# A change to a kernel

A Trainium2 kernel in raw Bass. Each change is traced through the code before it is run; then its result is given, and at the end why.

## The inputs

From the reference program:

~~~python
kernel_name = 'mk_cond_resid_d4_seqx_r4_0da226'
~~~

The reference program's inputs, by name, type and shape:

~~~text
x: float32 [2, 1024, 256]
cond_64: float32 [2, 64]
fside_16xSxS_0: float32 [16, 1024, 1024]
mask_BxS_bf1: bool [2, 1024]
mask_BxS_bk0: bool [2, 1024]
L0_cond_g_norm: float32 [256]
L0_cond_Wq: float32 [256, 1024]
L0_cond_Wkv: float32 [256, 128]
L0_cond_q_scale: float32 [64]
L0_cond_k_scale: float32 [64]
L0_cond_null_attn_bias: float32 [16]
L0_cond_w0: float32 [1, 256]
L0_cond_b0: float32 [256]
L0_cond_g0: float32 [256]
L0_cond_w1: float32 [256, 256]
L0_cond_b1: float32 [256]
L0_cond_g1: float32 [256]
L0_cond_w2: float32 [256, 16]
L0_cond_b2: float32 [16]
L0_cond_Wout: float32 [1024, 256]
L0_cond_g_out: float32 [256]
L1_cond_g_in: float32 [256]
L1_cond_null_attn_bias: float32 [16]
L1_cond_Wq: float32 [256, 1024]
L1_cond_Wkv: float32 [256, 128]
L1_cond_Wo: float32 [1024, 256]
L1_cond_g_out: float32 [256]
L2_cond_wt: float32 [8, 256]
L2_cond_wg: float32 [8, 64]
L2_cond_w_gate: float32 [8, 256, 128]
L2_cond_w_up: float32 [8, 256, 128]
L2_cond_w_down: float32 [8, 128, 256]
L2_cond_sw_gate: float32 [256, 256]
L2_cond_sw_up: float32 [256, 256]
L2_cond_sw_down: float32 [256, 256]
L3_cond_wt: float32 [8, 256]
L3_cond_wg: float32 [8, 64]
L3_cond_w_gate: float32 [8, 256, 128]
L3_cond_w_up: float32 [8, 256, 128]
L3_cond_w_down: float32 [8, 128, 256]
L3_cond_sw_gate: float32 [256, 256]
L3_cond_sw_up: float32 [256, 256]
L3_cond_sw_down: float32 [256, 256]
~~~

## The kernel

This version passes the check below. Parts that the changes do not touch are left out, as marked.

~~~python
import concourse.bass as bass
from concourse import mybir
from contextlib import ExitStack
F32 = mybir.dt.float32
F16 = mybir.dt.float16
I32 = mybir.dt.int32
U8 = mybir.dt.uint8
ALU = mybir.AluOpType
ACT = mybir.ActivationFunctionType
AX = mybir.AxisListType.X
P = 128
B, S, D = 2, 1024, 256
H, DH = 16, 64
# ... lines 14 to 16 left out
HU = 4
# ... lines 18 to 20 left out
UW = HU * DH
# ... lines 22 to 27 left out
WS = 256.0
# ... lines 29 to 32 left out
class Plan:
    def __init__(self):
# ... lines 35 to 37 left out
        for n in range(self.steps):
            self.first_group.append(len(self.groups))
            nk = self.tile(n) + 1
            first = nk if nk <= 2 else (nk + 1) // 2
            self.groups.append((n, 0, first))
            if first < nk:
                self.groups.append((n, first, nk - first))
# ... lines 45 to 57 left out
def model(nc, a, out):
    plan = Plan()
    N = plan.steps
    ctx = ExitStack()
    with ctx:
# ... lines 63 to 65 left out
            return ctx.enter_context(nc.psum_tensor(name, shape, F32))
        def sem(name):
            return ctx.enter_context(nc.semaphore(name))
        table = nc.dram_tensor("rel_table", (H, TAB), F32).ap()
        x = sb("x", [P, B * TILES, D])
        bias = sb("bias", [P, 2, HU, S])
        moe_w = sb("moe_w", [P, 7680])
        wq = [sb(f"wq{i}", [P, 2, KC, INNER], F16) for i in range(2)]
        wkv = [sb(f"wkv{i}", [P, 2, KC, 2 * DH], F16) for i in range(2)]
        wo = [sb(f"wo{i}", [P, 2, INNER // P, D], F16) for i in range(2)]
        stage = sb("stage", [P, 2, 2048])
        k_a = [sb(f"k_a{i}", [P, B, S], F16) for i in range(2)]
        k_b = [sb(f"k_b{i}", [P, B, S], F16) for i in range(2)]
        v_s = [sb(f"v_s{i}", [P, B * TILES, 2, DH], F16) for i in range(2)]
# ... lines 80 to 85 stand in the diff
        xt = sb("xt", [P, 2, 2, B, KC, P], F16)
        xn = sb("xn", [P, B, D])
        st6 = sb("st6", [P, B, 6])
        mv = sb("mv", [P, B, 2])
        rstd = sb("rstd", [P, B])
        k_d = sb("k_d", [P, B, 2 * DH])
        k_sq = sb("k_sq", [P, B, DH])
        k_ss = sb("k_ss", [P, B])
        k_r = sb("k_r", [P, B])
        biased = sb("biased", [P, 2, S])
        probs = sb("probs", [P, 2, S])
        p_hi = sb("p_hi", [P, 4, 4 * P], F16)
        p_lo = sb("p_lo", [P, 4, 4 * P], F16)
# ... lines 99 to 108 left out
        o_16 = sb("o_16", [P, 2, UW], F16)
        ot = sb("ot", [P, 2, UW // P, P], F16)
        ident16 = sb("ident16", [P, P], F16)
# ... lines 112 to 123 left out
        w_nk = [sb(f"w_nk{i}", [P, 2, KC, H], F16) for i in range(2)]
# ... lines 125 to 156 left out
        xr = moe_w[:, 7168:7680].bitcast(F16).rearrange("p (a b c n) -> p a b c n", a=2, b=B, c=KC)
# ... lines 158 to 160 left out
        wt_s = sb("wt_s", [P, 2, 2, KC, E], F16)
# ... lines 162 to 175 left out
        moe_h = [moe_w[:, :].bitcast(F16),
                 bias[:, :, :, :].rearrange("p a h n -> p (a h n)")[:, 0:7680].bitcast(F16)]
        def moe_view(layer, hl, off, n):
            base = 2 * off_base[off]
            size = off_size[off]
            return moe_h[layer][:, base + hl * size: base + hl * size + n]
        sizes = {"gate": 2048, "up": 2048, "down": 2048, "sgate": 512, "sup": 512, "sdown": 512}
        off_base, off_size, at = {}, {}, 0
        for name, size in sizes.items():
            off_base[name], off_size[name] = at, size
            at += size
        sc = [pb(f"sc{i}", [P, S]) for i in range(2)]
        tp = [pb(f"tp{i}", [P, 512]) for i in range(2)]
        op = pb("op", [P, 512])
# ... lines 190 to 195 stand in the diff
            return sum(by_dma(i) for i in range(u + 1))
        def pe_turns(u):
            return u + 1 - dma_turns(u)
        def halves_last(u):
            return sum(not halves_first(i) for i in range(u))
        def outputs_read(eng, u):
            if by_dma(u):
                eng.wait_ge(s_turn, 16 * dma_turns(u))
            else:
                eng.wait_ge(s["ot"], pe_turns(u))
        def heads(t, e):
            return t.rearrange("p (c e q) -> p e c q", e=2, q=P)[:, e]
        def null_of(u):
            if u < NU // 2:
                return neg_null[:, u % 4, :]
            T, at_ = divmod(u, UNITS)
            return null_t[:, T % 2, at_ % B, at_ // B * HU:(at_ // B + 1) * HU]
        def free_banks(n):
            return 0 <= n < N - 4 and all(plan.tile(i) < TILES // 2 for i in range(n + 1, n + 4))
        def banks(n):
            if free_banks(n):
                return sc[1][:, 512:1024] if n % HU == 0 else aux, sc[n % 2][:, 512:1024]
            return aux, tp[0] if n < 0 else aux
        def sems(part, names):
            return {name: sem(part + "_" + name) for name in names.split()}
        setup = sems("setup", """mhalf ident ident16 rel place ones penalty big nss nrinv
                    mt gt cb lg lgh half vec var root u tanh h pt t mm mid stats rstd n tanh2 h2
                    pad tab""")
# ... lines 224 to 230 stand in the diff
        job_done = sem("job_done")
        dve_chain = sem("dve_chain")
        pool_chain = sem("pool_chain")
# ... lines 234 to 239 stand in the diff
        def bcast(ap, n):
            return bass.AP(ap.tensor, ap.offset, [[0, P], [1, n]])
        def turned(t):
            dims = [list(d) for d in t.ap]
            step_, n_ = dims[-1]
            dims[-1] = [-step_, n_]
            return bass.AP(t.tensor, t.offset + (n_ - 1) * step_, dims)
        def flat(t):
            names_ = {3: "p a b -> p (a b)", 4: "p a b c -> p (a b c)"}
            return t.rearrange(names_[len(t.shape)]) if len(t.shape) > 2 else t
        jobs = []
        for i, pre in ((0, "L0_cond_"), (1, "L1_cond_")):
            w_o = a[pre + ("Wout" if i == 0 else "Wo")]
# ... lines 253 to 296 left out
            T, at_ = divmod(u, UNITS)
            return T * (UNITS - B) + max(0, at_ - B + 1)
        def load_job(eng, jn):
            if jn >= 2:
                eng.wait_ge(job_done, job_end[jn - 2])
            if jn in (3, 6):
                eng.wait_ge(s["wnk"], jn // 3)
            for src, at_, (c, n_) in jobs[jn][0]:
                eng.dma_start(stage[:, jn % 2, at_:at_ + c * n_].rearrange("p (c n) -> p c n", c=c),
                              src).then_inc(s_stage[jn % 2], 16)
        def turn_outputs(eng, u):
            if not by_dma(u):
                return
            eng.wait_ge(s["o_n"], u + 1)
# ... lines 311 to 316 stand in the diff
            if r == 0:
                eng.wait_ge(setup["pad"], 1)
            eng.wait_ge(setup["tab"], r + 1)
            eng.dma_start(table[:, c0:c0 + w], tab[:, c0:c0 + w]).then_inc(table_in, 16)
        def load_bias(eng, g):
            step, hg = g // HG, g % HG
            layer, t = step // TILES, step % TILES
            w = P * (t + 1)
            if g >= 2:
                eng.wait_ge(s["biased"], UNITS // HG * HU * (g - 1))
            if layer == 0:
                if g % (2 * HG) == 0:
                    eng.wait_ge(table_in, 16 * (g // (2 * HG) + 1))
                src = bass.AP(table.tensor, hg * HU * TAB + (TILES - 1 - t) * P, [[1, P], [TAB, HU], [1, w]])
# ... lines 331 to 333 left out
            eng.dma_start(bias[:, g % 2, :, 0:w], src).then_inc(s_bias[g % 2], 16)
        HEAD_LOADS = 5
        LATE_LOADS = 3
        NU = N // HU
        U0 = NU // 2
# ... lines 339 to 358 left out
        def _(sp):
            x_in = a["x"].rearrange("b (t p) n -> p b t n", p=P)
            x_sb = x[:, :, :].rearrange("p (b t) n -> p b t n", b=B)
            sp.dma_start(cond_n, a["cond_64"]).then_inc(s_in["moe"], 16)
            for i, pre in ((0, "L2_cond_"), (1, "L3_cond_")):
                sp.dma_start(wt_n[:, i, :], a[pre + "wt"]).then_inc(s_in["moe"], 16)
                sp.dma_start(wg_n[:, i, :], a[pre + "wg"]).then_inc(s_in["moe"], 16)
            sp.dma_start(x_sb[:, :, 0, :], x_in[:, :, 0, :]).then_inc(s_in["x"], 16)
            load_job(sp, 0)
            sp.dma_start(w1_sb[:, :, :], a["L0_cond_w1"].rearrange("(k p) n -> p k n", p=P)).then_inc(s_in["w1"], 16)
            load_job(sp, 1)
            sp.dma_start(w2_sb[:, :, :], a["L0_cond_w2"].rearrange("(k p) n -> p k n", p=P)).then_inc(s_in["w2"], 16)
            sp.dma_start(b2_sb[:, :], a["L0_cond_b2"].rearrange("(h a) -> h a", a=1)).then_inc(s_in["w2"], 16)
            for i, v in enumerate(("mask_BxS_bf1", "mask_BxS_bk0")):
                mk = a[v]
                sp.dma_start(mask_words[DH:P, i, :], bass.AP(mk.tensor, mk.offset, [[0, DH], [1, B * S // 4]]))\
                    .then_inc(s_in["mask"], 16)
            sp.wait_ge(s_stage[1], 16)
            sp.dma_start(g_out[0][:, :], bcast(a["L0_cond_g_out"], D)).then_inc(s_in["late"], 16)
            sp.dma_start(g_out[1][:, :], bcast(a["L1_cond_g_out"], D)).then_inc(s_in["late"], 16)
            sp.dma_start(null_b[1][:, :], bcast(a["L1_cond_null_attn_bias"], H)).then_inc(s_in["late"], 16)
            for b in range(B):
                sp.dma_start(x_sb[:, b, 1:TILES, :], x_in[:, b, 1:TILES, :]).then_inc(s_in["x1"], 16)
            load_job(sp, 2)
            write_table(sp, 0)
            load_bias(sp, 0)
            load_bias(sp, 1)
            n_jobs = 3
# ... lines 387 to 400 stand in the diff
            for ch in range(CHUNKS):
                for half in range(2):
                    sp.wait_ge(f["y"], CHUNK * EB * (CHUNKS + ch + 1) - 2 * (1 - half))
                    bt, t0 = divmod(ch * CHUNK + 2 * half, TILES)
                    sp.dma_start(out[bt, t0 * P:(t0 + 2) * P, :].rearrange("(t p) n -> p t n", p=P),
                                 x[:, ch * CHUNK + 2 * half:ch * CHUNK + 2 * half + 2, :]).then_inc(f["out"], 16)
            sp.wait_ge(f["out"], 2 * 16 * CHUNKS)
        @block.gpsimd
        def _(pool):
            gp = nc.gpsimd
            chain = [0]
            def link(ins):
                chain[0] += 1
# ... lines 414 to 427 left out
            gp.memset(q_b[DH:P, :, :], BIG).then_inc(setup["big"], 1)
# ... lines 429 to 438 left out
            def low_half(n):
                jn, hi, lo, at_, w, gain, gc = pieces[n]
                pool.wait_ge(setup["half"], (2, 4 if at_ % INNER < UW else 6, 7 + at_ // 1024)[jn])
                gp.tensor_tensor(lo, stage[:, jn % 2, at_:at_ + w], hi, ALU.subtract).then_inc(job_done, 1)
            def piece(n):
# ... lines 444 to 446 left out
                if gain is None:
                    link(gp.tensor_scalar(src, src, WS, 1.0, ALU.mult, ALU.mult))
                else:
                    link(gp.tensor_scalar(src, src, g_in[gain][:, gc:gc + 1], WS, ALU.mult, ALU.mult))
                link(gp.tensor_copy(hi, src))
                gp.tensor_tensor(lo, src, hi, ALU.subtract).then_inc(job_done, 1)
            split = [0]
            def split_to(n):
                while split[0] < n:
                    piece(split[0])
                    split[0] += 1
            def lo_of(en):
                pool.wait_ge(f["h_hi"], en + 1)
# ... lines 460 to 467 stand in the diff
                    low_half(split[0])
                    split[0] += 1
            pool.wait_ge(setup["mhalf"], 1)
            for n in range(FIRST, LAST):
                m, k = divmod(n, HU)
                if n == -15:
                    rel_root()
                    low_to(job_end[0])
                if n == -13:
                    pool.wait_ge(s_in["head"], 16 * HEAD_LOADS)
                    pool.wait_ge(s_in["mask"], 2 * 16)
                    pool.wait_ge(job_done, split[0])
                    pool.wait_ge(setup["root"], 2)
# ... lines 481 to 493 left out
                if k == 1 and 1 <= m <= NU:
# ... lines 495 to 501 left out
                    if halves_first(u):
# ... lines 503 to 505 left out
                        last = gp.tensor_tensor(o_16[:, 1, :], o_f, o_16[:, 0, :], ALU.subtract)
                    last.then_inc(s["o_n"], 1)
                if k == 2 and 0 <= m + 3 < U0:
# ... lines 509 to 513 left out
                    link(gp.tensor_scalar(q_r2[:, u % 2, :], q_r2[:, u % 2, :], 1e12 / WS, 1.0, ALU.min, ALU.mult))
                    pool.wait_ge(s["q_na"], u + 1)
                    q_h = q_n[:, u % 2, :].rearrange("p (h d) -> p h d", h=HU)
# ... lines 517 to 529 left out
                if k == 3 and 0 <= m < NU:
                    u = m
                    pool.wait_ge(s["probs"], HU * (u + 1))
                    gp.tensor_tensor(d_null[:, :], neg_max[:, u % 2, :], null_of(u), ALU.subtract)\
                        .then_inc(s["d_null"], 1)
                    if m + 2 < NU:
# ... lines 536 to 546 left out
                if k == 3 and 0 <= m + 2 < U0:
# ... lines 548 to 552 left out
                    gp.tensor_tensor(null_of(u), null_of(u), null_b[0][:, hs], ALU.subtract).then_inc(s["null"], 1)
                for T in range(STEPS):
                    n0 = T * STEP_N
                    if n == n0 - 17:
                        pool.wait_ge(s["x_st"], T + 1)
                        link(gp.tensor_scalar(rstd[:, :], mv[:, :, 1], EPS, 0.0, ALU.add, ALU.add))
                        gp.tensor_tensor(rstd[:, :], rstd[:, :], mhalf[:, 0:B], ALU.pow).then_inc(s["x_rs"], 1)
                    if n == n0 - 11 and T < TILES:
                        pool.wait_ge(s["kv_act"], kv_acts(T))
                        link(gp.tensor_tensor(k_r[:, :], k_ss[:, :], mhalf[:, 0:B], ALU.pow))
                        gp.tensor_scalar(k_r[:, :], k_r[:, :], 1e12 / WS, 1.0, ALU.min, ALU.mult)\
                            .then_inc(s["kv_r"], 1)
                    if n == n0 - 9 and T < TILES:
                        pool.wait_ge(s["kv_d"], T + 1)
                        gp.tensor_copy(k_d[:, :, DH:2 * DH], k_d[:, :, 0:DH]).then_inc(s["k_dup"], 1)
                if k == 0 and 2 <= m <= NU + 1 and (m - 2) % UNITS >= B:
# ... lines 569 to 597 left out
                if k == 1 and job_end[2] <= split[0] < job_end[9]\
# ... lines 599 to 605 left out
                    if split[0] == job_end[8]:
                        pool.wait_ge(s["q_proj"], U0)
# ... lines 608 to 615 left out
        def _(act):
            ac = nc.scalar
# ... lines 618 to 627 left out
            def table_tanh(r):
                act.wait_ge(setup["root"], 1 if r == 0 else 2)
                act.wait_ge(setup["u"], 2 * r + 2)
                for i in range(2):
                    k_ = TILES - 2 - 2 * r + i
                    ac.activation(re[:, i, :], rh[:, i, :], ACT.Tanh, scale=rel_rs[:, k_:k_ + 1])\
                        .then_inc(setup["tanh"], 1)
            def table_turned(r, bank):
                act.wait_ge(setup["pt"], 2 * r + 1)
                ac.activation(rht.rearrange("p c k n -> p (c k n)"), bank, ACT.Copy).then_inc(setup["t"], 1)
            def table_tanh2(r, bank):
# ... lines 639 to 641 left out
                for kc in range(KC):
                    ac.activation(turned_re[:, kc, :], bank[:, kc * 2 * P:(kc + 1) * 2 * P], ACT.Tanh,
                                  scale=g1_c[:, kc:kc + 1]).then_inc(setup["tanh2"], 1)
            halves = [0]
            def weight_half(jn, kc, per, c0, c1):
# ... lines 647 to 649 left out
                ac.activation(src, src, ACT.Copy, scale=g_ws[:, kc:kc + 1]).then_inc(act_chain, 1)
                halves[0] += 1
                act.wait_ge(act_chain, halves[0])
                ac.activation(dst, src, ACT.Copy).then_inc(setup["half"], 1)
            def out_half(c):
                act.wait_ge(s_stage[0], stage_value[2])
                src = stage[:, 0, c * 1024:(c + 1) * 1024]
                ac.activation(src, src, ACT.Copy, scale=WS).then_inc(act_chain, 1)
                halves[0] += 1
                act.wait_ge(act_chain, halves[0])
                ac.activation(flat(wo[0][:, 0])[:, c * 1024:(c + 1) * 1024], src, ACT.Copy).then_inc(setup["half"], 1)
# ... lines 661 to 663 left out
            def x_hi(cn):
                for kc, bank in enumerate(first_banks(cn)):
                    act.wait_ge(f["xt"], KC * cn + kc + 1)
                    if cn >= 2 and kc == 0:
                        act.wait_ge(f["gu"], EB * (cn - 1))
                    ac.activation(mx_hi[:, cn % 2, kc, :], bank, ACT.Copy).then_inc(f["xt_hi"], 1)
            def gate_exp(cn):
                act.wait_ge(f["shifted"], cn + 1)
                ac.activation(gl[1][:, :, :], gl[0][:, :, :], ACT.Exp).then_inc(f["exp"], 1)
            def tenth(en):
# ... lines 674 to 676 left out
                ac.activation(g_t, sc[en % 2][:, 0:512], ACT.Copy, scale=0.01 / WS).then_inc(f["tenth"], 1)
            def half(en):
# ... lines 679 to 681 left out
                ac.activation(h_hi[:, en % 4, :], h_f[:, en % 2, :], ACT.Copy).then_inc(f["h_hi"], 1)
            for n in range(FIRST, LAST):
# ... lines 684 to 688 left out
                if n == -12:
                    for c0, c1 in ((0, UW), (UW, INNER)):
# ... lines 691 to 697 left out
                first, second = banks(n)
                i = n + 1
                if 0 <= i < N:
# ... lines 701 to 708 left out
                        act.wait_ge(s["denom"], u - 1)
                    ac.activation(probs[:, i % 2, 0:w], biased[:, i % 2, 0:w], ACT.Exp,
                                  bias=neg_max[:, u % 2, i % HU:i % HU + 1], scale=-1.0,
                                  accum_out=rows[:, u % 2, i % HU:i % HU + 1]).then_inc(s["probs"], 1)
                if k == 0 and 0 <= m - 2 < NU:
                    u = m - 2
                    act.wait_ge(s["y"], u + 1)
                    if u % UNITS < B:
                        if u >= UNITS:
                            act.wait_ge(s["x_new"], (u // UNITS - 1) * B + u % B + 1)
                        dst = y_acc[:, u % B, :]
                    else:
                        if y_adds(u) >= 2:
# ... lines 722 to 728 stand in the diff
                        act.wait_ge(s["scores"], HU * (u - 1))
                    for e in range(2):
                        ac.activation(heads(q_b[0:DH, u % 2, :], e),
                                      first[e * DH:(e + 1) * DH, 0:UW].rearrange("p (c q) -> p c q", q=P), ACT.Copy)\
                            .then_inc(s["q_hi"], 1)
                if k == 1 and 0 <= m + 3 < NU:
                    u = m + 3
                    act.wait_ge(s["q_proj"], u + 1)
                    if u < U0:
                        if u >= 1:
# ... lines 739 to 746 stand in the diff
                        layer, t = divmod(T, TILES)
                        if n == n0 - 15:
                            act.wait_ge(s["xt"], T + 1)
                            if T >= 2:
                                act.wait_ge(s["q_proj"], UNITS * (T - 1))
                            ac.activation(xt[:, T % 2, 0, :, :, :].rearrange("p b c n -> p (b c n)"), second[:, :], ACT.Copy)\
                                .then_inc(s["xt_hi"], 1)
                            if layer == 0:
                                if T >= 1:
                                    act.wait_ge(s["q_proj"], UNITS * T)
                                ac.activation(xr[:, 0, :, :, :].rearrange("p b c n -> p (b c) n"),
                                              turned(second.rearrange("p (c n) -> p c n", n=P)), ACT.Copy)\
                                    .then_inc(s["xr_hi"], 1)
                        if n == n0 - 11:
                            act.wait_ge(s["kv"], T + 1)
                            if T >= 1:
                                act.wait_ge(s["kt"], T)
                            kv_ps = second[:, 0:B * 2 * DH].rearrange("p (b n) -> p b n", b=B)
                            if layer == 0:
                                for bt in range(B):
                                    ac.activation(k_sq[:, bt, :], kv_ps[:, bt, 0:DH], ACT.Square,
                                                  accum_out=k_ss[:, bt:bt + 1]).then_inc(s["kv_act"], 1)
                                    ac.activation(k_d[:, bt, 0:DH], kv_ps[:, bt, 0:DH], ACT.Copy).then_inc(s["kv_act"], 1)
                            else:
                                for i_ in range(2):
                                    ac.activation(k_d[:, :, i_ * DH:(i_ + 1) * DH], kv_ps[:, :, 0:DH], ACT.Copy,
                                                  scale=1.0 / WS).then_inc(s["kv_act"], 1)
                            ac.activation(v_s[layer][:, t::TILES, 0, :], kv_ps[:, :, DH:2 * DH], ACT.Copy, scale=1.0 / WS)\
                                .then_inc(s["kv_act"], 1)
                        if n == n0 - 7:
                            act.wait_ge(s["kt"], T + 1)
                            ac.activation(k_a[layer][:, :, t * P:(t + 1) * P],
                                          second[:, 0:B * P].rearrange("p (b n) -> p b n", b=B), ACT.Copy)\
                                .then_inc(s["k_hi"], 1)
                    if k == 2 and 0 <= m - 1 < NU and not by_dma(m - 1):
                        u = m - 1
                        act.wait_ge(s["ot"], pe_turns(u))
                        if halves_first(u):
                            o_t = second.bitcast(F16)[:, 0:2 * UW].rearrange("p (c q) -> p c q", q=P)
                            ac.activation(ot[:, :, :, :].rearrange("p h c q -> p (h c) q"),
                                          turned(o_t) if u < U0 else o_t, ACT.Copy).then_inc(s["ot_in"], 1)
                        else:
                            o_t = second[:, 0:UW].rearrange("p (c q) -> p c q", q=P)
                            ac.activation(ot[:, 0, :, :], turned(o_t) if u < U0 else o_t, ACT.Copy)\
# ... lines 791 to 799 left out
                for j in range(max(1, len(now))):
                    if j < len(now):
# ... lines 802 to 806 left out
                        ac.activation(p_hi[:, gi % 4, 0:nb * P], tp[gi % 2][:, 0:nb * P], ACT.Copy)\
# ... lines 808 to 810 left out
                if k == 3 and 0 <= m < NU:
# ... lines 812 to 815 left out
                    ac.activation(p_null[:, :], d_null[:, :], ACT.Exp).then_inc(s["p_null"], 1)
# ... lines 817 to 835 left out
        def _(dve):
# ... lines 837 to 842 left out
            def table_vectors():
# ... lines 844 to 851 left out
                for i in range(2):
                    last = ve.tensor_scalar(rvec[:, i, :], rvec[:, i, :], r_mv[:, i, 0:1], 0.5, ALU.subtract, ALU.mult)
                link(last)
                link(ve.tensor_tensor_reduce(out=junk, in0=rvec[:, 0, :], in1=rvec[:, 1, :], scale=8.0 / D, scalar=0.0,
# ... lines 856 to 884 left out
            def table_scale(r):
                dve.wait_ge(setup["rstd"], r + 1)
                for i in range(2):
                    last = ve.tensor_scalar(rh[:, i, :], rh[:, i, :], r_mv[:, i, 0:1], r_rs[:, i:i + 1],
                                            ALU.subtract, ALU.mult)
# ... lines 890 to 900 left out
            def row_gains(src):
                dve.wait_ge(setup["gt"], 1)
                ve.tensor_scalar(g_ws[:, :], src[:, 0:KC], WS, None, ALU.mult)
# ... lines 904 to 909 left out
            def x_lo(cn, kc):
                bank = first_banks(cn)[kc]
                dve.wait_ge(f["xt_hi"], KC * cn + kc + 1)
                ve.tensor_tensor(mx_lo[:, cn % 2, kc, :], bank, mx_hi[:, cn % 2, kc, :], ALU.subtract)\
                    .then_inc(f["xt_lo"], 1)
            def over_e(t_):
                return t_[:, :].unsqueeze(2).to_broadcast([P, CHUNK, E])
            def gate_shift(cn):
# ... lines 918 to 920 left out
                link(ve.scalar_tensor_tensor(gl[2][:, :, :], logit_bank(cn).rearrange("p (t e) -> p t e", t=CHUNK),
                                             0.5 / WS, lg_half[:, layer, bt, :].unsqueeze(1).to_broadcast([P, CHUNK, E]),
                                             ALU.mult, ALU.add))
                link(ve.reduce_max(gm[0][:, :], gl[2][:, :, :], AX))
                ve.tensor_tensor(gl[0][:, :, :], gl[2][:, :, :], over_e(gm[0]), ALU.subtract).then_inc(f["shifted"], 1)
# ... lines 926 to 942 left out
            def gate_weights(cn):
                link(ve.scalar_tensor_tensor(gm[4][:, :], gm[2][:, :], 1e-20, gm[3][:, :], ALU.add, ALU.add))
                link(ve.reciprocal(gm[5][:, :], gm[4][:, :]))
                link(ve.tensor_scalar(gl[3][:, :, :], gl[5][:, :, :], 0.0, 1.0 / WS, ALU.is_lt, ALU.mult))
                link(ve.tensor_tensor(gl[3][:, :, :], gl[3][:, :, :], gl[2][:, :, :], ALU.mult))
                ve.tensor_tensor(comb[:, cn % 2, :, :], gl[3][:, :, :], over_e(gm[5]), ALU.mult).then_inc(f["comb"], 1)
            def y_evict(en):
                cn, e = divmod(en, EB)
                ch = cn % CHUNKS
                for i in range(CHUNK):
# ... lines 953 to 959 left out
                    weight = comb[:, cn % 2, i, e:e + 1] if e < E else 1.0 / WS
                    ve.scalar_tensor_tensor(x_t, tp[i // 2][:, (i % 2) * D:(i % 2 + 1) * D], weight, x_t,
                                            ALU.mult, ALU.add).then_inc(f["y"], 1)
            def leaky(en):
                dve.wait_ge(f["tenth"], en + 1)
                ve.scalar_tensor_tensor(g_l, sc[en % 2][:, 0:512], 1.0 / WS, g_t, ALU.mult, ALU.max)\
                    .then_inc(f["leaky"], 1)
            def product(en):
# ... lines 968 to 970 left out
                ve.scalar_tensor_tensor(h_f[:, en % 2, :], sc[en % 2][:, 512:1024], 1.0 / WS, g_l,
                                        ALU.mult, ALU.mult).then_inc(f["h"], 1)
            def null_columns(l):
                link(ve.tensor_copy(w_nk[l][:, 0, :, :], w_nkf[:, :, :]))
                ve.tensor_tensor(w_nk[l][:, 1, :, :], w_nkf[:, :, :], w_nk[l][:, 0, :, :], ALU.subtract)\
# ... lines 976 to 988 left out
            def null_norm():
                dve.wait_ge(s_in["head"], 16 * HEAD_LOADS)
                ve.tensor_tensor_reduce(out=null_sq[:, :], in0=null_k[:, :], in1=null_k[:, :], scale=1.0, scalar=0.0,
                                        op0=ALU.mult, op1=ALU.add, accum_out=null_r[:, :]).then_inc(setup["nss"], 1)
                link(ve.scalar_tensor_tensor(k_scale[:, :], k_scale[:, :], 8.0, q_scale[:, :], ALU.mult, ALU.mult))
            def null_step(j):
                p_, part = divmod(j, 2)
                prod = null_p[:, 0:UW].rearrange("p (h d) -> p h d", h=HU)
                if p_ == KC * HG:
                    null_columns(1)
                elif part == 0:
                    if p_ == 0:
                        dve.wait_ge(job_done, job_end[4])
                    src = stage[:, 0, p_ * UW:(p_ + 1) * UW].rearrange("p (h d) -> p h d", h=HU)
# ... lines 1003 to 1006 left out
            def gate_prep(src):
                dve.wait_ge(setup["mt"], 1)
                link(ve.tensor_scalar(wt_f[:, :, :, :].rearrange("p l k e -> p (l k e)"), src[:, 0:32], WS, None, ALU.mult))
                for l in range(2):
                    link(ve.tensor_copy(wt_s[:, l, 0, :, :], wt_f[:, l, :, :]))
                    ve.tensor_tensor(wt_s[:, l, 1, :, :], wt_f[:, l, :, :], wt_s[:, l, 0, :, :], ALU.subtract)
# ... lines 1013 to 1024 left out
            for n in range(FIRST, LAST):
# ... lines 1026 to 1044 left out
                first, second = banks(n)
                if k == 1 and 1 <= m <= NU:
# ... lines 1047 to 1049 left out
                    ve.tensor_tensor(o_raw[:, :, :], op[:, 0:UW].rearrange("p (h d) -> p h d", h=HU),
# ... lines 1051 to 1054 left out
                if 0 <= i < N:
# ... lines 1056 to 1058 left out
                    dve.wait_ge(s["scores"], i + 1)
                    if i >= 2:
                        dve.wait_ge(s["probs"], i - 1)
                    if i % HU == 0:
                        if u < U0:
# ... lines 1064 to 1072 left out
                    ve.tensor_tensor_reduce(out=biased[:, i % 2, 0:w], in0=sc[i % 2][:, 0:w],
                                            in1=bias[:, g % 2, i % HU, 0:w], scale=-1.0,
# ... lines 1075 to 1077 left out
                for T in range(STEPS):
# ... lines 1079 to 1081 left out
                    if n == n0 - 17:
                        if layer == 1:
                            dve.wait_ge(s["x_new"], B * (T - TILES + 1))
                        if T == 0:
                            dve.wait_ge(s_in["x"], 16)
                        if T == 1:
                            dve.wait_ge(s_in["x1"], 2 * 16)
                        for bt in range(B):
                            last = ve.bn_stats(st6[:, bt, :], x[:, tiles[bt], :])
                        link(last)
                        for bt in range(B):
                            last = ve.bn_aggr(mv[:, bt, :], st6[:, bt, :])
                        last.then_inc(s["x_st"], 1)
                    if n == n0 - 16:
                        dve.wait_ge(s["x_rs"], T + 1)
                        for bt in range(B):
# ... lines 1098 to 1104 stand in the diff
                        ve.tensor_tensor(heads(q_a[DH:P, u % 2, :], e),
                                         first[e * DH:(e + 1) * DH, 0:UW].rearrange("p (c q) -> p c q", q=P),
                                         heads(q_b[0:DH, u % 2, :], e), ALU.subtract).then_inc(s["q_lo"], 1)
                def small():
                    for T in range(STEPS):
                        n0 = T * STEP_N
                        layer, t = divmod(T, TILES)
                        if n == n0 - 15:
                            dve.wait_ge(s["xt_hi"], T + 1)
                            if layer == 0:
                                dve.wait_ge(s["xr_hi"], T + 1)
                            ve.tensor_tensor(xt[:, T % 2, 1, :, :, :].rearrange("p b c n -> p (b c n)"), second[:, :],
                                             xt[:, T % 2, 0, :, :, :].rearrange("p b c n -> p (b c n)"), ALU.subtract)\
                                .then_inc(s["xt_lo"], 1)
                            if layer == 0:
                                ve.tensor_tensor(xr[:, 1, :, :, :].rearrange("p b c n -> p (b c) n"),
                                                 turned(second.rearrange("p (c n) -> p c n", n=P)),
                                                 xr[:, 0, :, :, :].rearrange("p b c n -> p (b c) n"), ALU.subtract)\
                                    .then_inc(s["xr_lo"], 1)
                        if n == n0 - 11:
                            dve.wait_ge(s["kv_act"], kv_acts(T))
                            kv_ps = second[:, 0:B * 2 * DH].rearrange("p (b n) -> p b n", b=B)
                            ve.scalar_tensor_tensor(v_s[layer][:, t::TILES, 1, :], kv_ps[:, :, DH:2 * DH], 1.0 / WS,
                                                    v_s[layer][:, t::TILES, 0, :], ALU.mult, ALU.subtract)\
                                .then_inc(s["kv_v"], 1)
                        if n == n0 - 7:
                            dve.wait_ge(s["k_hi"], T + 1)
                            cols = slice(t * P, (t + 1) * P)
                            ve.tensor_tensor(k_b[layer][0:DH, :, cols],
                                             second[0:DH, 0:B * P].rearrange("p (b n) -> p b n", b=B),
                                             k_a[layer][0:DH, :, cols], ALU.subtract).then_inc(s["k_lo"], 1)
# ... lines 1136 to 1141 left out
                            else:
# ... lines 1143 to 1145 left out
                                ve.scalar_tensor_tensor(null_t[:, T % 2, :, :], nl_ps, -DH ** -0.5 / WS,
                                                        null_b[1][:, :].unsqueeze(1).to_broadcast([P, B, H]),
                                                        ALU.mult, ALU.subtract).then_inc(s["null_t"], 1)
                    if k == 2 and 0 <= m - 1 < NU and not halves_first(m - 1):
                        u = m - 1
                        dve.wait_ge(s["ot_hi"], halves_last(u) + 1)
                        o_t = second[:, 0:UW].rearrange("p (c q) -> p c q", q=P)
                        ve.tensor_tensor(ot[:, 1, :, :], turned(o_t) if u < U0 else o_t, ot[:, 0, :, :], ALU.subtract)\
# ... lines 1154 to 1162 left out
                for j in range(max(1, len(now))):
                    if j < len(now):
# ... lines 1165 to 1167 left out
                        ve.tensor_tensor(p_lo[:, gi % 4, 0:nb * P], tp[gi % 2][:, 0:nb * P],
                                         p_hi[:, gi % 4, 0:nb * P], ALU.subtract).then_inc(s["p_lo"], 1)
# ... lines 1170 to 1188 left out
                if (k == 1 and 0 <= m + 3 < U0 and n != -3) or n == -2:
                    u = m + 3
                    dve.wait_ge(s["q_sq"], u + 1)
                    if u >= 1:
                        dve.wait_ge(s["q_nd"], u)
                    ve.reduce_sum(q_ss[:, :], q_sq[:, :, :], AX).then_inc(s["q_ss"], 1)
# ... lines 1195 to 1209 left out
                for T in range(TILES):
                    if n == T * STEP_N - 10:
                        dve.wait_ge(s["kv_r"], T + 1)
# ... lines 1213 to 1215 left out
                        last.then_inc(s["kv_d"], 1)
                for p_ in range(STEPS * B):
# ... lines 1218 to 1223 left out
                    if n == HU * (mu + 2) + 2:
                        dve.wait_ge(s["y_rs"], p_ + 1)
                        ve.tensor_scalar(y_acc[:, bt, :], y_acc[:, bt, :], y_mv[:, 0:1], y_rs[:, 0:1],
                                         ALU.subtract, ALU.mult).then_inc(s["y_n"], 1)
# ... lines 1228 to 1253 left out
        def _(pe):
            te = nc.tensor
            def three(out_, l_hi, l_lo, r_hi, r_lo, first, last):
                te.matmul(out_, l_hi, r_hi, start=first, stop=False)
# ... lines 1258 to 1304 left out
            def take(second_, *after):
                b_ = 2
                if free_banks(slot_n) and (second_ or slot_n % HU == 0):
                    b_ = slot_n % 2 if second_ else 1
                if slot_n < 0 and second_:
                    b_ = 3
                release(b_)
                free[b_] = after
            def pv(gi):
# ... lines 1314 to 1322 left out
                if gi == plan.first_group[n] and plan.unit(n) % UNITS == 0 and h == 0:
                    pe.wait_ge(s["kv_v"], plan.unit(n) // UNITS + 1)
# ... lines 1325 to 1334 left out
            def x_t(cn):
                ch = cn % CHUNKS
                for kc, bank in enumerate(first_banks(cn)):
# ... lines 1338 to 1340 left out
                    else:
                        if cn == 1:
                            release(2)
                            pe.wait_ge(s["o_raw"], NU)
                        if cn <= 2:
                            pe.wait_ge(s["x_new"], STEPS * B - 2 + cn)
                        pe.wait_ge(f["xt_lo"], KC * (cn - 1) + kc + 1)
# ... lines 1348 to 1354 left out
                    last.then_inc(f["xt"], 1)
            def logits(cn):
                layer = cn // CHUNKS
                pe.wait_ge(f["xt_lo"], KC * (cn + 1))
# ... lines 1359 to 1409 left out
            for n in range(FIRST, LAST):
# ... lines 1411 to 1415 left out
                if n == -9:
                    table_turn(0, 1, sc[0][:, 0:512])
                if n == -8:
                    table_out(0, sc[1][0:H, 0:2 * P])
                slot_n = n
                first, second = banks(n)
                i = n + 3
                if 0 <= i < N:
                    layer, t, u = plan.layer(i), plan.tile(i), plan.unit(i)
                    bt, h = u % B, i % HU
                    if i == 0:
                        pe.wait_ge(setup["big"], 1)
                        pe.wait_ge(setup["penalty"], 2)
# ... lines 1429 to 1435 stand in the diff
                        pe.wait_ge(s["biased"], i - 1)
                    cols = slice(h * P, (h + 1) * P)
                    w = P * (t + 1)
                    if w > 512:
                        release(i % 2)
                        free[i % 2] = ()
                    for c0 in range(0, w, 512):
                        cw = min(512, w - c0)
                        o_ = sc[i % 2][:, c0:c0 + cw]
                        te.matmul(o_, q_a[:, u % 2, cols], k_a[layer][:, bt, c0:c0 + cw], start=True, stop=False)
                        last = te.matmul(o_, q_b[:, u % 2, cols], k_b[layer][:, bt, c0:c0 + cw],
                                         start=False, stop=True)
                    last.then_inc(s["scores"], 1)
                if k == 0 and 0 <= m - 2 < NU:
                    u = m - 2
                    layer, hg = u // U0, (u % UNITS) // B
                    take(False, (s["y_s"], u + 1))
                    if by_dma(u):
                        pe.wait_ge(s_turn, 16 * dma_turns(u))
                    else:
                        pe.wait_ge(s["ot_in"], pe_turns(u))
                    if u % U0 == 0:
                        pe.wait_ge(job_done, job_end[3 * layer + 2])
                    for cc in range(UW // P):
                        rows_ = hg * (UW // P) + cc
                        last = three(first[:, 0:D], ot[:, 0, cc, :], ot[:, 1, cc, :],
# ... lines 1462 to 1468 stand in the diff
                    if u < U0:
                        pe.wait_ge(s["q_nd"], u + 1)
                    for c in range(UW // P):
                        last = te.transpose(first[:, c * P:(c + 1) * P], q_n[:, u % 2, c * P:(c + 1) * P], ident[:, :])
                    last.then_inc(s["q_t"], 1)
                if k == 1 and 0 <= m + 3 < NU:
# ... lines 1475 to 1481 stand in the diff
                        pe.wait_ge(s["xt_lo"], T + 1)
                        if T == TILES:
                            pe.wait_ge(job_done, job_end[4])
                    if T == 0 and bt == 0:
                        pe.wait_ge(job_done, job_end[0] + KC * (hg + 1))
                    for kc in range(KC):
                        cols = slice(hg * UW, (hg + 1) * UW)
                        x_q = xr if layer == 0 else xt[:, T % 2]
                        last = three(first[:, 0:UW], x_q[:, 0, bt, kc, :], x_q[:, 1, bt, kc, :],
                                     wq[layer][:, 0, kc, cols], wq[layer][:, 1, kc, cols],
                                     kc == 0, kc == KC - 1)
                    last.then_inc(s["q_proj"], 1)
                def small():
                    for T in range(STEPS):
                        n0 = T * STEP_N
                        layer, t = divmod(T, TILES)
                        if n == n0 - 15:
                            take(True, (s["xt_lo"], T + 1), (s["xr_lo"], min(T + 1, TILES)))
                            pe.wait_ge(s["xn"], T + 1)
                            for bt in range(B):
                                for kc in range(KC):
                                    at_ = (bt * KC + kc) * P
                                    last = te.transpose(second[:, at_:at_ + P], xn[:, bt, kc * P:(kc + 1) * P], ident[:, :])
                            last.then_inc(s["xt"], 1)
                        if n == n0 - 11:
                            take(True, (s["kv_v"], T + 1))
                            pe.wait_ge(s["xt_lo"], T + 1)
                            if t == 0:
                                pe.wait_ge(job_done, job_end[3 * layer])
                            for bt in range(B):
                                for kc in range(KC):
                                    last = three(second[:, bt * 2 * DH:(bt + 1) * 2 * DH],
                                                 xt[:, T % 2, 0, bt, kc, :], xt[:, T % 2, 1, bt, kc, :],
                                                 wkv[layer][:, 0, kc, :], wkv[layer][:, 1, kc, :],
                                                 kc == 0, kc == KC - 1)
                            last.then_inc(s["kv"], 1)
                        if n == n0 - 7:
                            take(True, (s["k_lo"], T + 1), (s["null_t"], T + 1))
                            if layer == 0:
                                pe.wait_ge(s["k_dup"], T + 1)
# ... lines 1522 to 1525 left out
                            x_q = xr if layer == 0 else xt[:, T % 2]
# ... lines 1527 to 1532 left out
                            last.then_inc(s["kt"], 1)
                    if k == 2 and 0 <= m - 1 < NU and not by_dma(m - 1):
                        u = m - 1
                        take(True, (s["ot_in"], pe_turns(u)))
# ... lines 1537 to 1540 left out
                        o_t = second.bitcast(F16)
                        for cc in range(UW // P):
                            cols = slice(cc * P, (cc + 1) * P)
                            if halves_first(u):
                                for hl in range(2):
                                    at_ = (hl * (UW // P) + cc) * P
# ... lines 1547 to 1551 left out
                    if step_ == TURN:
                        take(True, (setup["t"], r + 1))
                        table_turn(r, 0, second)
                    if step_ == MIX:
                        take(True, (setup["mid"], 2 * r + 1 + at_))
                        table_mix(r, at_, second[:, 0:D])
                    if step_ == TURN2:
                        take(True, (setup["h2"], r + 1))
                        table_turn(r, 1, second)
                    if step_ == OUT:
                        take(True, (setup["tab"], r + 1))
# ... lines 1563 to 1619 left out
~~~

## The check

Each version is built for the chip and then run in the instruction-level simulator with its race detector on. The run must end, and the outputs must be finite and agree with the reference within bounds. A version can fail by a data race, a semaphore race, a deadlock, NaN or inf, wrong values, a read of memory that it has not written, or a refusal by the build. The simulator fills memory that was never written with NaN and refuses most reads of bytes that still belong to an earlier tile.

## Change 1, to the kernel above

~~~diff
--- before.py
+++ after.py
@@ -80,6 +80,7 @@
         q_a = sb("q_a", [P, 2, HU * P], F16)
         q_b = sb("q_b", [P, 2, HU * P], F16)
         q_n = sb("q_n", [P, 2, UW])
+        q_16 = q_n[:, :, :].bitcast(F16).rearrange("p a (h e d) -> p a h e d", h=HU, e=2)
         q_sq = sb("q_sq", [P, HU, DH])
         q_ss = sb("q_ss", [P, HU])
         q_r2 = sb("q_r", [P, 2, HU])
@@ -190,6 +191,10 @@
         aux = pb("aux", [P, 512])
         def halves_first(u):
             return u // UNITS % TILES >= TILES // 2
+        def queries_by_dma(u):
+            return u >= U0
+        def query_turns(u):
+            return sum(queries_by_dma(i) for i in range(u + 1))
         def by_dma(u):
             return u // UNITS >= TILES + TILES // 2
         def dma_turns(u):
@@ -224,7 +229,7 @@
         s = sems("attn", """scores bias biased probs
                     pt p_hi p_lo pv
                     q_proj q_sq q_ss q_nd q_na q_t q_hi q_lo q_dup wnk null_t null
-                    x_st x_rs xn xt xt_hi xt_lo xr_hi xr_lo kv kv_act kv_r kv_d kv_v k_dup kt k_hi k_lo
+                    q_high q_low x_st x_rs xn xt xt_hi xt_lo xr_hi xr_lo kv kv_act kv_r kv_d kv_v k_dup kt k_hi k_lo
                     d_null p_null denom r_den o_null o_raw o_n ot ot_hi ot_in y y_s y_acc
                     y_st y_rs y_n x_new""")
         f = sems("moe", """xt xt_hi xt_lo logit shifted exp comb gu tenth leaky h h_hi h_lo down y out""")
@@ -234,6 +239,7 @@
         act_chain = sem("act_chain")
         table_in = sem("table_in")
         s_turn = sem("outputs_turned")
+        s_queries = sem("queries_turned")
         s_bias = [sem(f"bias_in{i}") for i in range(2)]
         s_stage = [sem(f"stage_in{i}") for i in range(2)]
         s_in = {name: sem("in_" + name) for name in ("x", "x1", "rel", "gain", "w1", "w2", "head", "late", "mask", "moe")}
@@ -311,6 +317,14 @@
             eng.wait_ge(s["y"], u)
             eng.dma_start_transpose(ot[:, :, :, :].rearrange("p h c q -> p (h c) q"),
                                     o_16[:, :, :].rearrange("p h n -> p (h n)")).then_inc(s_turn, 16)
+        def turn_queries(eng, u):
+            if not (u < NU and queries_by_dma(u)):
+                return
+            eng.wait_ge(s["q_low"], query_turns(u))
+            if u >= 2:
+                eng.wait_ge(s["scores"], HU * (u - 1))
+            eng.dma_start_transpose(q_a[:, u % 2, :].rearrange("p (h q) -> p h q", q=P),
+                                    q_16[:, u % 2, :, :, :].rearrange("p h e d -> p (h e d)")).then_inc(s_queries, 16)
         def write_table(eng, r):
             c0 = (TILES - 2 - 2 * r) * P
             w = 2 * P if r else TAB - c0
@@ -387,14 +401,17 @@
             for g in range(2, STEPS * HG):
                 if g % HG == 0 and g <= 3 * HG:
                     write_table(sp, g // HG)
-                for u in (2 * g - 5, 2 * g - 4):
-                    turn_outputs(sp, u)
+                turn_queries(sp, 2 * g - 2)
+                turn_outputs(sp, 2 * g - 5)
+                turn_queries(sp, 2 * g - 1)
+                turn_outputs(sp, 2 * g - 4)
                 load_bias(sp, g)
                 if n_jobs < 10 and g == load_at(n_jobs) + 1:
                     load_job(sp, n_jobs)
                     n_jobs += 1
             load_job(sp, n_jobs)
             for u in range(2 * STEPS * HG - 5, NU):
+                turn_queries(sp, u + 3)
                 turn_outputs(sp, u)
             for jn in range(n_jobs + 1, len(jobs)):
                 load_job(sp, jn)
@@ -460,8 +477,12 @@
                 gp.tensor_tensor(h_lo[:, en % 4, :], h_f[:, en % 2, :], h_hi[:, en % 4, :], ALU.subtract)\
                     .then_inc(f["h_lo"], 1)
             def query_copy(u):
-                pool.wait_ge(s["q_hi"], 2 * (u + 1))
-                gp.tensor_copy(q_a[0:DH, u % 2, :], q_b[0:DH, u % 2, :]).then_inc(s["q_dup"], 1)
+                if queries_by_dma(u):
+                    pool.wait_ge(s_queries, 16 * query_turns(u))
+                    gp.tensor_copy(q_b[0:DH, u % 2, :], q_a[0:DH, u % 2, :]).then_inc(s["q_dup"], 1)
+                else:
+                    pool.wait_ge(s["q_hi"], 2 * (u + 1))
+                    gp.tensor_copy(q_a[0:DH, u % 2, :], q_b[0:DH, u % 2, :]).then_inc(s["q_dup"], 1)
                 pool.wait_ge(s["q_dup"], u + 1)
             def low_to(n):
                 while split[0] < n:
@@ -722,7 +743,7 @@
                             act.wait_ge(s["y_acc"], y_adds(u) - 1)
                         dst = y_s[:, :]
                     ac.activation(dst, first[:, 0:D], ACT.Copy, scale=1.0 / WS).then_inc(s["y_s"], 1)
-                if k == 3 and 0 <= m + 2 < NU:
+                if k == 3 and 0 <= m + 2 < NU and not queries_by_dma(m + 2):
                     u = m + 2
                     act.wait_ge(s["q_t"], u + 1)
                     if u >= 2:
@@ -739,8 +760,15 @@
                             act.wait_ge(s["q_ss"], u)
                         ac.activation(q_sq[:, :, :].rearrange("p h d -> p (h d)"), first[:, 0:UW], ACT.Square)\
                             .then_inc(s["q_sq"], 1)
-                    ac.activation(q_n[:, u % 2, :], first[:, 0:UW], ACT.Copy, scale=1.0 if u < U0 else DH ** -0.5 / WS)\
-                        .then_inc(s["q_na"], 1)
+                    if u < U0:
+                        ac.activation(q_n[:, u % 2, :], first[:, 0:UW], ACT.Copy).then_inc(s["q_na"], 1)
+                    else:
+                        if query_turns(u - 2) > 0:
+                            act.wait_ge(s_queries, 16 * query_turns(u - 2))
+                        else:
+                            act.wait_ge(s["q_t"], u - 1)
+                        ac.activation(q_16[:, u % 2, :, 0, :], first[:, 0:UW].rearrange("p (h d) -> p h d", h=HU),
+                                      ACT.Copy, scale=DH ** -0.5 / WS).then_inc(s["q_high"], 1)
                 def small():
                     for T in range(STEPS):
                         n0 = T * STEP_N
@@ -1098,7 +1126,13 @@
                             last = ve.tensor_scalar(xn[:, bt, :], x[:, tiles[bt], :], mv[:, bt, 0:1],
                                                     rstd[:, bt:bt + 1], ALU.subtract, ALU.mult)
                         last.then_inc(s["xn"], 1)
-                if k == 3 and 0 <= m + 2 < NU:
+                if k == 1 and U0 <= m + 3 < NU:
+                    u = m + 3
+                    dve.wait_ge(s["q_high"], query_turns(u))
+                    ve.scalar_tensor_tensor(q_16[:, u % 2, :, 1, :], first[:, 0:UW].rearrange("p (h d) -> p h d", h=HU),
+                                            DH ** -0.5 / WS, q_16[:, u % 2, :, 0, :], ALU.mult, ALU.subtract)\
+                        .then_inc(s["q_low"], 1)
+                if k == 3 and 0 <= m + 2 < NU and not queries_by_dma(m + 2):
                     u = m + 2
                     dve.wait_ge(s["q_hi"], 2 * (u + 1))
                     for e in range(2):
@@ -1429,7 +1463,8 @@
                         pe.wait_ge(setup["tab"], 1)
                     if h == 0:
                         pe.wait_ge(s["q_dup"], u + 1)
-                        pe.wait_ge(s["q_lo"], 2 * (u + 1))
+                        if not queries_by_dma(u):
+                            pe.wait_ge(s["q_lo"], 2 * (u + 1))
                         if u % UNITS == 0:
                             pe.wait_ge(s["k_lo"], u // UNITS + 1)
                     if i >= 2:
@@ -1462,7 +1497,7 @@
                                      wo[layer][:, 0, rows_, :], wo[layer][:, 1, rows_, :],
                                      cc == 0, cc == UW // P - 1)
                     last.then_inc(s["y"], 1)
-                if k == 3 and 0 <= m + 2 < NU:
+                if k == 3 and 0 <= m + 2 < NU and not queries_by_dma(m + 2):
                     u = m + 2
                     take(False, (s["q_lo"], 2 * (u + 1)))
                     pe.wait_ge(s["q_na"], u + 1)
@@ -1475,7 +1510,10 @@
                     u = m + 3
                     layer = u // U0
                     T, hg, bt = u // UNITS, (u % UNITS) // B, u % B
-                    take(False, (s["q_na"], u + 1), (s["q_sq"], min(u + 1, U0)))
+                    if u < U0:
+                        take(False, (s["q_na"], u + 1), (s["q_sq"], u + 1))
+                    else:
+                        take(False, (s["q_high"], query_turns(u)), (s["q_low"], query_turns(u)))
                     if hg == 0:
                         if layer == 0:
                             pe.wait_ge(s["xr_lo"], T + 1)
~~~

### Trace

1. The hunks, in order.
- `q_16`: an fp16 view of `q_n`, shape [128, 2, 4, 2, 64].
- `queries_by_dma(u)` is `u >= U0`, and `query_turns` counts such units.
- Semaphores `q_high`, `q_low` and `s_queries` are added.
- `turn_queries`: a transposing DMA from SP, `q_16[:, u%2]` to `q_a[:, u%2]`, adding 16 to `s_queries`.
- SP loop: turns of queries 2g-2 and 2g-1 interleaved with outputs 2g-5 and 2g-4, plus a tail with u+3.
- `query_copy`: Pool waits on `s_queries` and copies `q_a[0:64]` to `q_b[0:64]`.
- ACT: the k == 3 eviction is limited to u < 64; at k == 1 the high half goes to `q_16`.
- DVE: the low half at k == 1; the k == 3 subtraction is limited.
- PE: the `q_lo` wait and the transposes are limited; `take` for `first` uses `q_high` and `q_low`.

2. Shapes and layout. Each `q_n` slot has 256 fp32, which is 512 fp16 = 4·2·64. The transpose sends column h·128 + e·64 + d of row q to partition e·64 + d, block h, column q. So `q_a[0:64]` gets the high half and `q_a[64:128]` the low half. The old path used `heads`, columns (c e q), with head 2c+e. That is the same order. `q_b[0:64]` becomes the high half again, and rows 64 to 127 keep `BIG`. The data is 2-byte, with 128 partitions, SBUF destination and an SP issue, which meets the Trainium skill's DMA page on transposes. All transposes stay on SP, one stream.

3. New engine operands. ACT reads PSUM and writes fp16 to SBUF. DVE reads one PSUM tensor and one SBUF tensor. Pool touches only SBUF. All are legal. DVE runs after `dve.wait_ge(s["q_high"], query_turns(u))`, so it does not share the bank with ACT's read. PE's next use of the bank is released by both semaphores. For u = 64 the counts are 1 and 1; for u = 127 they are 64 and 64. This closes.

4. Does ACT overwrite `q_n` too early? u = 64: `query_turns(62)` is 0, so it waits `q_t >= 63`, the transpose of unit 62, same slot. u = 65 waits `q_t >= 64`. u = 66 waits `s_queries >= 16`, meant as the turn of unit 64. DVE's low half follows `q_high`. The slots are right, provided that a count of 16k really means turn k.

5. Are `q_a` and `q_b` free? The turn of u waits `scores >= 4(u-1)`, so the scores of unit u-2 are done. For u = 64 that is 252, covering unit 62. Pool writes `q_b` only after the turn, and PE waits `q_dup >= u+1`. Dropping the `q_lo` wait costs nothing, since the DMA writes both halves. This too depends on the meaning of `s_queries`.

6. SP order and coverage. With g = 2..63 the queries are 2..125, and the first real one is g = 33, u = 64. The tail u = 123, 124 turns 126 and 127; `u < NU` drops 128 to 130. Can SP block itself? The turn of 2g-1 needs the last score of unit 2g-3, PE slot 4(2g-3). The output turn before it, 2g-5, needs `o_n` around slot 4(2g-4)+1. PE needs query 2g-1 at slot 4(2g-2)+1, later than both. `load_bias(g)` needs biased index 8g-9, a score PE issues at slot 8g-12, before query 2g is needed at 4(2g-1)+1. The tail's `load_job` waits on an old `job_end`. No cycle appears.

7. Does each wait on `s_queries` have one set of increments that can meet it? All turns add 16 to one semaphore. Pool waits 16 for unit 64, 32 for unit 65, and so on; ACT waits the same values two units later. That needs the turn of u+1 to be issued only after the turn of u has completed.

8. Turn of 65, at g = 33. SP issues the turn of 64. `turn_outputs(sp, 61)` returns at once, because `by_dma` starts at unit 96. SP then waits `q_low >= 2` and `scores >= 256`.
`q_low` 2 comes from DVE after `q_high` 2, and ACT's unit 65 waits `q_t >= 64`. Nothing there waits on the turn of 64.
`scores` 256 means units 0 to 63, i = 255, issued in PE slot 252. PE first waits for `q_dup >= 65` at i = 256, slot 253, which is later.

9. Is there an indirect edge? Score 255 waits `biased >= 254`, whose last member is index 253 of unit 63. DVE's `biased` waits on scores and on older `probs`. Pool's `d_null` for unit 62 precedes the printed tail `if m + 2 < NU`, where the body is left out; the old copy needed `q_hi`, made at k == 3 of m = 62, so a copy for 64 cannot come before that. Pool's `o_n` for unit 62 at k == 1, m = 63, is slot 253, after score 255. No printed edge joins the turn of 64 to score 255.

10. A middle pair, turns of 80 and 81. SP waits `q_low >= 18` and `scores >= 320`, units up to 79. ACT's unit 81 waits `s_queries >= 16 * query_turns(79)`, which is 16·16 = 256, two turns back. Scores of unit 79 need `q_dup` 80, hence the turn of 79. The turn of 80, count 272, is needed by neither. For the even case, u = 82, `load_bias(41)` waits `biased >= 320`, units up to 79, which does not cover the turn of 81. For units near 127 the interleaved output turns wait on older outputs and give no edge to the neighbouring query turn either.

11. So two turns can be in flight together on one semaphore. The Trainium skill's DMA page states that the increments come as separate +1s from up to 16 engines, that completion is not FIFO per issuing engine, and that two DMAs in flight sharing a semaphore can satisfy an intermediate wait early; it asks for one semaphore per in-flight slot. Pool's wait for 16 at unit 64 can then be met partly by increments of turn 65, and Pool would read `q_a[0:64]` of a turn still landing. By contrast `turn_outputs` waits `s["y"] >= u`, and `y` of u-1 itself waits on `s_turn`, so that single semaphore is serialized. `s_bias` and `s_stage` are split by parity.

12. Remaining places. The fp16 high and low values are the same quantities as before with the same scale, so finite values would match. Space grows by nothing, since `q_16` is a view. Whether a left-out line uses `q_n` otherwise in layer 1 cannot be seen.

13. Weighing. Layout, hazards on slots and SP order hold. The fault is the shared `s_queries` with intermediate waits while adjacent turns are unordered, first met at turns 64 and 65. The stale read of `q_a` would be its consequence, so a semaphore race is the first failure expected. The remaining doubt is whether the checker treats DMAs of one queue as ordered, or whether an unseen wait orders them.

Verdict before the run: it fails with a semaphore race (chance of passing: 27 in 100).

### Result

The version failed with a semaphore race.

~~~text
SemaphoreRace: SP (I-165) increments semaphore 211:queries_turned from 16 to 32 and is not ordered after Pool (I-2938)'s wait for it >= 16, which can be met by SP (I-162) (incremented it to 16) and also by this update: on hardware the wait may pass after either.
~~~

## Trying a fix

Step 11 found this fault: SP (I-162) is the turn of unit 64, SP (I-165) the turn of 65, and Pool (I-2938) the wait for 16 on `queries_turned`. A repair can separate adjacent turns; one semaphore per slot parity does so and keeps both in flight.

~~~diff
--- before.py
+++ after.py
@@ -240,5 +240,5 @@
         table_in = sem("table_in")
         s_turn = sem("outputs_turned")
-        s_queries = sem("queries_turned")
+        s_queries = [sem(f"queries_turned{i}") for i in range(2)]
         s_bias = [sem(f"bias_in{i}") for i in range(2)]
         s_stage = [sem(f"stage_in{i}") for i in range(2)]
@@ -325,5 +325,6 @@
                 eng.wait_ge(s["scores"], HU * (u - 1))
             eng.dma_start_transpose(q_a[:, u % 2, :].rearrange("p (h q) -> p h q", q=P),
-                                    q_16[:, u % 2, :, :, :].rearrange("p h e d -> p (h e d)")).then_inc(s_queries, 16)
+                                    q_16[:, u % 2, :, :, :].rearrange("p h e d -> p (h e d)"))\
+                .then_inc(s_queries[u % 2], 16)
         def write_table(eng, r):
             c0 = (TILES - 2 - 2 * r) * P
@@ -479,5 +480,5 @@
             def query_copy(u):
                 if queries_by_dma(u):
-                    pool.wait_ge(s_queries, 16 * query_turns(u))
+                    pool.wait_ge(s_queries[u % 2], 16 * ((query_turns(u) + 1) // 2))
                     gp.tensor_copy(q_b[0:DH, u % 2, :], q_a[0:DH, u % 2, :]).then_inc(s["q_dup"], 1)
                 else:
@@ -765,5 +766,5 @@
                     else:
                         if query_turns(u - 2) > 0:
-                            act.wait_ge(s_queries, 16 * query_turns(u - 2))
+                            act.wait_ge(s_queries[u % 2], 16 * ((query_turns(u - 2) + 1) // 2))
                         else:
                             act.wait_ge(s["q_t"], u - 1)
~~~

Units 64 and 65 each wait for 16 on their own semaphore, and 66 and 67 for 32. The turn of u+2 waits for the scores of u, which follow `q_dup` and so Pool's wait; it also waits for `q_low` of u+2, which follows ACT's wait. One more semaphore is needed, and 211 leaves room below 256. A data race or a deadlock in left-out lines could still show, but the printed orders close, so a pass is likely. Chance of passing: 85 in 100.

The patched version passed the check.

The pass confirms that waits counted per parity close the race. The run was not on a chip. The patch cures the fault, adds no wait, keeps adjacent turns free to overlap and gives up one more semaphore. "211 leaves room below 256" is weak arithmetic: 211 is one index, and `s_bias`, `s_stage` and `s_in` take 14 more after it. The build's acceptance settles the room. No other printed place needs mending.

## Why change 1 failed

The deciding rule: an increment that a wait does not count is safe when it is ordered after that wait, or after the increments that the wait counted. The Trainium skill's DMA page gives the reason, as step 11 says. Before the change no DMA filled `q_a`: ACT, DVE and Pool each raised their own semaphore in program order. On a chip Pool could copy stale `q_a` bytes; harm follows from that page, but was not run.

The trace in hindsight. Step 8 decided it, with 10 and 11, and those steps hold: the turn of 65 waits only for `q_low` 2 and `scores` 256, and neither needs the turn of 64. Step 9 leaned partly on left-out Pool lines for the order around slot 252. The failing run settles step 13's doubts: being on one SP queue does not order the updates for the checker, and no unseen wait does. The pass of the patched version bears out the slot, layout and SP order arguments of steps 2 to 6 as far as the check reaches.

To carry over. When a change issues double-buffered DMAs on one semaphore and waits for intermediate multiples of 16, check that each next DMA is ordered after the waits for the earlier value, or after the completions they count. If only the DMA two back is so ordered, use one semaphore per slot, or add a wait that gives the missing order.
